# Reworked start-up of the first stage: weight transposes in the wide PSUM tensor, constant loads on another queue, and the b1 load and transpose moved into the pipeline

A Trainium2 kernel in raw Bass, reviewed for correctness before it was run.

## The reference

~~~python
import numpy as np
import jax
import jax.numpy as jnp
def _softmax(x, axis=-1):
    return jax.nn.softmax(x, axis=axis)
def _gelu(x):
    return jax.nn.gelu(x, approximate=True)
def _silu(x):
    return jax.nn.silu(x)
def _sigmoid(x):
    return jax.nn.sigmoid(x)
def _layernorm(x, axis=-1, eps=1e-05):
    m = jnp.mean(x, axis=axis, keepdims=True)
    v = jnp.var(x, axis=axis, keepdims=True)
    return (x - m) / jnp.sqrt(v + eps)
def _scatter_add(tgt, idx, src, axis=0):
    return tgt.at[idx].add(src)
def _segment_sum(src, seg, n):
    return jax.ops.segment_sum(src, seg, n)
kernel_name = 'mk_vit_tower_d1_tok_img1024_r4_af2d76'
def setup_inputs(seed: int=0):
    np.random.seed(seed)
    _w = jnp.asarray
    def _rec_inputs():
        import jax
        import jax.numpy as jnp
        _rk = jax.random.key(seed)
        x = -0.000125008 + 0.999885 * jax.random.normal(jax.random.fold_in(_rk, 1), (32, 4, 128, 256), jnp.float32)
        return x
    x = _rec_inputs()
    def _L0_tok_setup():
        import jax, jax.numpy as jnp
        import numpy as np
        key = jax.random.key(seed)
        k1, k2 = jax.random.split(key, 2)
        B, N, S, F = (16, 4, 128, 256)
        EMB = 256
        video_reps = jax.random.normal(k1, (B, N, S, F), dtype=jnp.float32)
        W = jax.random.normal(k2, (EMB, N * F), dtype=jnp.float32) * 0.02
        b = jnp.zeros((EMB,), dtype=jnp.float32)
        return {'video_reps': video_reps, 'W': W, 'b': b}
    _L0_tok_all = _L0_tok_setup()
    _L0_tok_in = {k: v for k, v in _L0_tok_all.items() if k in ('W', 'b')}
    del _L0_tok_all
    def _L0_attn_setup():
        import jax, jax.numpy as jnp
        import numpy as np
        D_MODEL = 256
        NUM_HEADS = 16
        D_K = D_MODEL // NUM_HEADS
        B, S = (4, 512)
        key = jax.random.key(seed)
        ks = jax.random.split(key, 9)
        s = 0.02
        return {'x': jax.random.normal(ks[0], (B, S, D_MODEL), dtype=jnp.float32), 'Wq': jax.random.normal(ks[1], (D_MODEL, D_MODEL), dtype=jnp.float32) * s, 'bq': jax.random.normal(ks[2], (D_MODEL,), dtype=jnp.float32) * s, 'Wk': jax.random.normal(ks[3], (D_MODEL, D_K), dtype=jnp.float32) * s, 'bk': jax.random.normal(ks[4], (D_K,), dtype=jnp.float32) * s, 'Wv': jax.random.normal(ks[5], (D_MODEL, D_K), dtype=jnp.float32) * s, 'bv': jax.random.normal(ks[6], (D_K,), dtype=jnp.float32) * s, 'Wo': jax.random.normal(ks[7], (D_MODEL, D_MODEL), dtype=jnp.float32) * s, 'bo': jax.random.normal(ks[8], (D_MODEL,), dtype=jnp.float32) * s}
    _L0_attn_all = _L0_attn_setup()
    _L0_attn_in = {k: v for k, v in _L0_attn_all.items() if k in ('Wq', 'bq', 'Wk', 'bk', 'Wv', 'bv', 'Wo', 'bo')}
    del _L0_attn_all
    def _L0_ffn_setup():
        import jax, jax.numpy as jnp
        import numpy as np
        D_MODEL = 256
        D_HIDDEN = 1024
        NUM_EXPERTS = 8
        B, T = (2, 512)
        key = jax.random.key(seed)
        ks = jax.random.split(key, 8)
        s = 0.02
        x = jax.random.normal(ks[0], (B, T, D_MODEL), dtype=jnp.float32)
        Wg = jax.random.normal(ks[1], (D_MODEL, NUM_EXPERTS), dtype=jnp.float32) * s
        bg = jnp.zeros((NUM_EXPERTS,), dtype=jnp.float32)
        W1 = jax.random.normal(ks[2], (NUM_EXPERTS, D_MODEL, D_HIDDEN), dtype=jnp.float32) * s
        b1 = jnp.zeros((NUM_EXPERTS, D_HIDDEN), dtype=jnp.float32)
        W2 = jax.random.normal(ks[3], (NUM_EXPERTS, D_HIDDEN, D_MODEL), dtype=jnp.float32) * s
        b2 = jnp.zeros((NUM_EXPERTS, D_MODEL), dtype=jnp.float32)
        return {'x': x, 'Wg': Wg, 'bg': bg, 'W1': W1, 'b1': b1, 'W2': W2, 'b2': b2}
    _L0_ffn_all = _L0_ffn_setup()
    _L0_ffn_in = {k: v for k, v in _L0_ffn_all.items() if k in ('Wg', 'bg', 'W1', 'b1', 'W2', 'b2')}
    del _L0_ffn_all
    return {'x': x, 'L0_tok_W': _L0_tok_in['W'], 'L0_tok_b': _L0_tok_in['b'], 'L0_attn_Wq': _L0_attn_in['Wq'], 'L0_attn_bq': _L0_attn_in['bq'], 'L0_attn_Wk': _L0_attn_in['Wk'], 'L0_attn_bk': _L0_attn_in['bk'], 'L0_attn_Wv': _L0_attn_in['Wv'], 'L0_attn_bv': _L0_attn_in['bv'], 'L0_attn_Wo': _L0_attn_in['Wo'], 'L0_attn_bo': _L0_attn_in['bo'], 'L0_ffn_Wg': _L0_ffn_in['Wg'], 'L0_ffn_bg': _L0_ffn_in['bg'], 'L0_ffn_W1': _L0_ffn_in['W1'], 'L0_ffn_b1': _L0_ffn_in['b1'], 'L0_ffn_W2': _L0_ffn_in['W2'], 'L0_ffn_b2': _L0_ffn_in['b2']}
def reference(x, L0_tok_W, L0_tok_b, L0_attn_Wq, L0_attn_bq, L0_attn_Wk, L0_attn_bk, L0_attn_Wv, L0_attn_bv, L0_attn_Wo, L0_attn_bo, L0_ffn_Wg, L0_ffn_bg, L0_ffn_W1, L0_ffn_b1, L0_ffn_W2, L0_ffn_b2):
    import jax
    import jax.numpy as jnp
    def _L0_tok_ref(video_reps, W, b):
        import jax, jax.numpy as jnp
        import numpy as np
        B, N, S, F = video_reps.shape
        base = video_reps[:, 0]
        others = video_reps[:, 1:]
        dots = jnp.einsum('bsf,bntf->bnst', base, others)
        n1 = jnp.linalg.norm(base, axis=-1)
        n2 = jnp.linalg.norm(others, axis=-1)
        sim = dots / n1[:, None, :, None] / n2[:, :, None, :]
        sim = jnp.nan_to_num(sim)
        aligned = jnp.einsum('bnst,bntf->bnsf', sim, others)
        feats = jnp.concatenate([base[:, None], aligned], axis=1)
        feats = jnp.moveaxis(feats, 1, 2).reshape(B, S, N * F)
        return feats @ W.T + b
    def _L0_attn_ref(x, Wq, bq, Wk, bk, Wv, bv, Wo, bo):
        import jax, jax.numpy as jnp
        import numpy as np
        D_MODEL = 256
        NUM_HEADS = 16
        D_K = D_MODEL // NUM_HEADS
        B, S = (4, 512)
        b, s, _ = x.shape
        Q = (x @ Wq + bq).reshape(b, s, NUM_HEADS, D_K)
        K = x @ Wk + bk
        V = x @ Wv + bv
        scale = 1.0 / jnp.sqrt(jnp.float32(D_K))
        scores = jnp.einsum('bqhd,bkd->bhqk', Q, K) * scale
        probs = jax.nn.softmax(scores, axis=-1)
        context = jnp.einsum('bhqk,bkd->bqhd', probs, V)
        context = context.reshape(b, s, D_MODEL)
        return context @ Wo + bo
    def _L0_ffn_ref(x, Wg, bg, W1, b1, W2, b2):
        import jax, jax.numpy as jnp
        import numpy as np
        D_MODEL = 256
        D_HIDDEN = 1024
        NUM_EXPERTS = 8
        B, T = (2, 512)
        gate_logits = jnp.einsum('btd,de->bte', x, Wg) + bg
        gate_scores = jax.nn.softmax(gate_logits, axis=-1)
        top1_idx = jnp.argmax(gate_scores, axis=-1)
        top1_mask = jax.nn.one_hot(top1_idx, NUM_EXPERTS, dtype=x.dtype)
        top1_weight = jnp.sum(gate_scores * top1_mask, axis=-1, keepdims=True)
        h = jax.nn.silu(jnp.einsum('btd,edh->bteh', x, W1) + b1)
        o = jnp.einsum('bteh,ehd->bted', h, W2) + b2
        y = jnp.sum(o * top1_mask[..., None], axis=2) * top1_weight
        return y
    h = _L0_tok_ref(x, L0_tok_W, L0_tok_b)
    h = h + _L0_attn_ref(_layernorm(h, axis=-1), L0_attn_Wq, L0_attn_bq, L0_attn_Wk, L0_attn_bk, L0_attn_Wv, L0_attn_bv, L0_attn_Wo, L0_attn_bo)
    h = h + _L0_ffn_ref(_layernorm(h, axis=-1), L0_ffn_Wg, L0_ffn_bg, L0_ffn_W1, L0_ffn_b1, L0_ffn_W2, L0_ffn_b2)
    return h
_drawn_inputs = setup_inputs
def setup_inputs(seed=0):
    import zlib
    import numpy as np
    out = dict(_drawn_inputs(seed))
    spreads = {'L0_tok_b': (0.0, 0.1),
     'L0_ffn_bg': (0.0, 0.32),
     'L0_ffn_b1': (0.0, 0.683),
     'L0_ffn_b2': (0.0, 0.1)}
    factors = {'L0_attn_Wq': 8.0,
     'L0_attn_bq': 8.0,
     'L0_attn_Wk': 8.0,
     'L0_attn_bk': 8.0,
     'L0_attn_bv': 4.735}
    for name, (base, spread) in spreads.items():
        noise = np.random.default_rng([zlib.crc32(name.encode()), seed]).standard_normal(out[name].shape)
        drawn = base * np.exp(spread * noise) if base else spread * noise
        out[name] = jnp.asarray(drawn.astype(out[name].dtype))
    for name, factor in factors.items():
        out[name] = (out[name] * factor).astype(out[name].dtype)
    return out
~~~

## The kernel before

This version passed the check below.

Parts that the change does not touch are left out, as marked.

~~~python
from contextlib import ExitStack
import concourse.bass as bass
from concourse import mybir
def wait(eng, sem, value):
    if not isinstance(value, int) or value > 0:
        eng.wait_ge(sem, value)
def wait_alone(eng, sem, value):
    if not isinstance(value, int):
        eng.wait_ge(sem, value)
        eng.nop(nofuse=True)
    elif value > 0:
        eng.wait_ge(sem, value)
def visit(i, u, lag, count):
    item, use, buf = 2 * i + (u - lag), i + (u - lag) // 2, (u - lag) % 2
    if isinstance(i, int) and not 0 <= item < count:
        return None
    return item, use, buf
def at_most(value, limit):
    return min(value, limit) if isinstance(value, int) else value
def run_steps(eng, count, lag, step):
    lead = lag + 2 + lag % 2
    for j in range(lead):
# ... lines 23 to 28 left out
def tower(nc, x, tok_W, tok_b, Wq, bq, Wk, bk, Wv, bv, Wo, bo, Wg, bg, W1, b1, W2, b2, out):
    fp32, bf16, i32 = mybir.dt.float32, mybir.dt.bfloat16, mybir.dt.int32
    fp32r = mybir.dt.float32r
    ALU, ACT, AX = mybir.AluOpType, mybir.ActivationFunctionType, mybir.AxisListType
    B, NV, P, F = x.shape
    E = tok_W.shape[0]
    DK = Wk.shape[1]
    HEADS = Wq.shape[1] // DK
    NE, _, HID = W1.shape
    KC = E // P
    HC = HID // P
    NO = NV - 1
    QKV = E + 2 * DK
    EPS = 1e-5
    TINY = 1e-37
    SCALE = DK ** -0.5
    TOKENS = B * P
    SUBS = 2
    SLOT_TOKENS = SUBS * P
    SLOTS = TOKENS // SLOT_TOKENS + NE - 1
    BLOCKS = SLOTS * SUBS
    FULL_SLOTS = TOKENS // SLOT_TOKENS
    TERMS = 6
    SROWS = TERMS * DK
    MPARTS = 2
    HB = HEADS // 4
    normed_rows = nc.dram_tensor("normed_rows", [TOKENS, E], fp32, kind="Internal").ap()
    residual_rows = nc.dram_tensor("residual_rows", [TOKENS, E], fp32, kind="Internal").ap()
    out_rows = out.rearrange("b s e -> (b s) e")
    ctx = ExitStack()
    with ctx:
        def sb(name, shape, dt=fp32):
            return ctx.enter_context(nc.sbuf_tensor(name, shape, dt))
        def pair(name, shape, dt=fp32):
            return [sb(f"{name}{k}", shape, dt) for k in range(2)]
        def sem(name):
            return ctx.enter_context(nc.semaphore(name))
        bank = [ctx.enter_context(nc.psum_tensor(f"bank{n}", [P, 512], fp32)) for n in range(4)]
        wide = ctx.enter_context(nc.psum_tensor("wide", [P, 4, 512], fp32))
        ident = sb("ident", [P, P])
        before = sb("before", [P, P], bf16)
        ones = sb("ones", [P, P], bf16)
        b1T = sb("b1T", [P, NE * HC])
        logits = sb("logits", [P, B, NE])
        row_id = sb("row_id", [P, BLOCKS], i32)
# ... lines 74 to 76 left out
        def sbf(name, shape, dt=fp32):
            return front.enter_context(nc.sbuf_tensor(name, shape, dt))
        identb = sbf("identb", [P, P], bf16)
        minus_half = sbf("minus_half", [P, NV])
        tok_bias = sbf("tok_bias", [P, E])
        qkv_w = sbf("qkv_w", [P, KC, QKV])
        qkv_w_hi, qkv_w_lo = sbf("qkv_w_hi", [P, KC, QKV], fp32r), sbf("qkv_w_lo", [P, KC, QKV], fp32r)
        qkv_bias = sbf("qkv_bias", [P, QKV])
        wo_w = sbf("wo_w", [P, KC, E])
        wo_bias = sbf("wo_bias", [P, E])
        gate_w = sbf("gate_w", [P, KC, NE])
        gate_bias = sbf("gate_bias", [P, NE])
        w0T_hi, w0T_lo = sbf("w0T_hi", [P, KC, E], fp32r), sbf("w0T_lo", [P, KC, E], fp32r)
        STRIDE = [1, 3, 4]
# ... lines 91 to 93 left out
        qkv_all = sbf("qkv_all", [P, B, QKV])
        def low_part(dst, src, hi_part):
            return nc.vector.tensor_tensor(dst, src, hi_part.bitcast(fp32), ALU.subtract)
        def split_products(acc, a_hi, a_lo, b_hi, b_lo, first, last):
            nc.tensor.matmul(acc, a_hi, b_hi, start=first, stop=False)
            nc.tensor.matmul(acc, a_hi, b_lo, start=False, stop=False)
            return nc.tensor.matmul(acc, a_lo, b_hi, start=False, stop=last)
        w_loaded, b1_loaded = [sem(f"w_loaded{n}") for n in range(NV)], sem("b1_loaded")
        gp_setup = sem("gp_setup")
        wT_ready, wT_hi_done, wT_copied = sem("wT_ready"), sem("wT_hi_done"), sem("wT_copied")
        qkv_w_in, qkv_w_hi_done, qkv_w_split = sem("qkv_w_in"), sem("qkv_w_hi_done"), sem("qkv_w_split")
        const_done, wo_bias_in = sem("const_done"), sem("wo_bias_in")
        part1 = ExitStack()
        def sb1(name, shape, dt=fp32):
            return part1.enter_context(nc.sbuf_tensor(name, shape, dt))
        xin = [sb1(f"xin{k}", [P, NV, F]) for k in range(2)]
        xT_hi = [sb1(f"xT_hi{k}", [P, NO, KC, P], fp32r) for k in range(2)]
        xT_lo = [sb1(f"xT_lo{k}", [P, NO, KC, P], fp32r) for k in range(2)]
        square = [sb1(f"square{k}", [P, NV, F]) for k in range(2)]
        norms2 = [sb1(f"norms2{k}", [P, NV]) for k in range(2)]
        inv_norm = [sb1(f"inv_norm{k}", [P, NV]) for k in range(2)]
        simT_hi = [sb1(f"simT_hi{k}", [P, NO, P], fp32r) for k in range(2)]
        simT_lo = [sb1(f"simT_lo{k}", [P, NO, P], fp32r) for k in range(2)]
# ... lines 117 to 125 left out
        xnT_lo = [sb1(f"xnT_lo{k}", [P, KC, P], fp32r) for k in range(2)]
        w_in = sb1("w_in", [P, E // P, NV * F])
        b1_in = sb1("b1_in", [NE * HC, P])
        x_loaded = [sem(f"x_loaded{k}") for k in range(2)]
        x01_ready, x01_hi_done, x01_lo_done = sem("x01_ready"), sem("x01_hi_done"), sem("x01_lo_done")
# ... lines 131 to 134 left out
        mix_ready, h_ready = sem("mix_ready"), sem("h_ready")
        bn_done, stats_ready = sem("bn_done"), sem("stats_ready")
        rstd1_done, shift1_done, xn_ready, hb_done = sem("rstd1_done"), sem("shift1_done"), sem("xn_ready"), sem("hb_done")
        xnT_ready, xnT_hi_done, xnT_lo_done = sem("xnT_ready"), sem("xnT_hi_done"), sem("xnT_lo_done")
        qkv_ready, qkv_stored = sem("qkv_ready"), sem("qkv_stored")
        x01_ps, x23_ps = bank[0], bank[1]
        base_ps, mix_ps = bank[2], bank[3]
        xn_ps = wide[:, 3, :]
        LAG1 = 3
        with nc.Block() as block:
            @block.sync
            def _(sp):
                for n in range(NV):
                    cols = slice(n * F, (n + 1) * F)
                    sp.dma_start(w_in[:, :, cols], tok_W[:, cols].rearrange("(a p) n -> p a n", p=P)).then_inc(w_loaded[n], 16)
                sp.dma_start(b1_in[:, :], b1.rearrange("e (c p) -> (e c) p", p=P)).then_inc(b1_loaded, 16)
                def step(i, u):
                    if v := visit(i, u, 0, B):
                        b, use, k = v
                        wait(sp, x23_ready, b - 1)
                        wait(sp, squares_done, b - 1)
                        sp.dma_start(xin[k][:, :, :], x[b].rearrange("n s f -> s n f")).then_inc(x_loaded[k], 16)
                run_steps(sp, B, 0, step)
            @block.gpsimd
            def _(gp):
                gp.memset(ident[:, :], 0.0).then_inc(gp_setup, 1)
                gp.memset(identb[:, :], 0.0).then_inc(gp_setup, 1)
                gp.memset(ones[:, :], 1.0).then_inc(gp_setup, 1)
                gp.memset(minus_half[:, :], -0.5).then_inc(gp_setup, 1)
                gp.wait_ge(gp_setup, 4)
                for t in (ident, identb):
                    gp.affine_select(out=t[:, :], in_=t[:, :], compare_op=ALU.not_equal, fill=1.0,
                                     base=0, pattern=[[-1, P]], channel_multiplier=1).then_inc(gp_setup, 1)
                gp.affine_select(out=before[:, :], in_=ones[:, :], compare_op=ALU.is_gt, fill=0.0,
                                 base=0, pattern=[[1, P]], channel_multiplier=-1).then_inc(gp_setup, 1)
                gp.dma_start(wo_bias[:, :], bo.partition_broadcast(P)).then_inc(wo_bias_in, 16)
                gp.wait_ge(wo_bias_in, 16)
                def step(i, u):
                    if v := visit(i, u, 2, B):
                        b, use, k = v
                        wait(gp, stats_ready, b + 1)
                        wait_alone(gp, xn_ready, b)
                        gp.tensor_scalar_add(ln_scale[:, 0:1], mean_var[k][:, 1:2], EPS).then_inc(rstd1_done, 1)
                        wait_alone(gp, rstd1_done, 2 * b + 1)
                        gp.tensor_tensor(ln_scale[:, 0:1], ln_scale[:, 0:1], minus_half[:, 0:1],
                                         ALU.pow).then_inc(rstd1_done, 1)
                        wait_alone(gp, rstd1_done, 2 * b + 2)
                        gp.tensor_scalar(ln_scale[:, 1:2], mean_var[k][:, 0:1], ln_scale[:, 0:1], -1.0,
                                         ALU.mult, ALU.mult).then_inc(shift1_done, 1)
                        wait(gp, shift1_done, b + 1)
                        wait_alone(gp, xnT_ready, b - 1)
                        gp.tensor_scalar(xn[k][:, :], h[k][:, :], ln_scale[:, 0:1], ln_scale[:, 1:2],
                                         ALU.mult, ALU.add).then_inc(xn_ready, 1)
                        gp.tensor_tensor(hb_all[:, b, :], h[k][:, :], wo_bias[:, :], ALU.add).then_inc(hb_done, 1)
                    if v := visit(i, u, 0, B):
                        b, use, k = v
                        wait(gp, squares_done, b + 1)
                        wait(gp, dots_lo_done, NO * (b - 1))
                        wait_alone(gp, h_ready, b - 1)
                        gp.tensor_scalar_max(norms2[k][:, :], norms2[k][:, :], TINY).then_inc(clamped, 1)
                        wait_alone(gp, clamped, b + 1)
                        gp.tensor_tensor(inv_norm[k][:, :], norms2[k][:, :], minus_half[:, :],
                                         ALU.pow).then_inc(inv_norm_ready, 1)
                run_steps(gp, B, LAG1, step)
            @block.tensor
            def _(pe):
                pe.wait_ge(gp_setup, 7)
                for n in range(NV):
                    pe.wait_ge(w_loaded[n], 16)
                    if n >= 2:
                        pe.wait_ge(wT_copied, n - 1)
                    for c in range(KC):
                        for a in range(E // P):
                            last = nc.tensor.transpose(bank[n % 2][:, (c * 2 + a) * P:(c * 2 + a + 1) * P],
                                                       w_in[:, a, n * F + c * P:n * F + (c + 1) * P], ident[:, :])
                    last.then_inc(wT_ready, 1)
                pe.wait_ge(b1_loaded, 16)
                nc.tensor.transpose(bank[2][:, 0:NE * HC], b1_in[:, :],
                                    ident[0:NE * HC, 0:NE * HC]).then_inc(wT_ready, 1)
                pe.wait_ge(wT_copied, NV + 1)
                def step(i, u):
                    if v := visit(i, u, 0, B):
                        b, use, k = v
                        pe.wait_ge(x_loaded[k], 16 * use + 16)
                        for half, ps, ready, copied in ((0, x01_ps, x01_ready, x01_lo_done),
                                                        (1, x23_ps, x23_ready, x23_lo_done)):
                            wait(pe, copied, b)
                            for n in range(2):
                                for c in range(KC):
                                    last = nc.tensor.transpose(ps[:, (n * KC + c) * P:(n * KC + c + 1) * P],
                                                               xin[k][:, 2 * half + n, c * P:(c + 1) * P], ident[:, :])
                            last.then_inc(ready, 1)
                    if v := visit(i, u, 2, B):
                        b, use, k = v
                        wait(pe, dots_lo_done, NO * b + NO)
                        wait(pe, h_ready, b)
                        for n in range(NO):
                            last = split_products(mix_ps[:, 0:E], simT_hi[k][:, n, :], simT_lo[k][:, n, :],
                                                  proj_hi[k][:, n, :], proj_lo[k][:, n, :], n == 0, n == NO - 1)
                        last.then_inc(mix_ready, 1)
                    if v := visit(i, u, 3, B):
                        b, use, k = v
                        wait(pe, xn_ready, b + 1)
                        wait(pe, qkv_stored, b)
                        for c in range(KC):
                            last = nc.tensor.transpose(xn_ps[:, c * P:(c + 1) * P], xn[k][:, c * P:(c + 1) * P],
                                                       ident[:, :])
                        last.then_inc(xnT_ready, 1)
                    if v := visit(i, u, 1, B):
                        b, use, k = v
                        wait(pe, x01_lo_done, b + 1)
                        wait(pe, x23_lo_done, b + 1)
                        for n in range(NO):
                            wait(pe, dots_lo_done, NO * (b - 1) + n + 1)
                            blocks = slice(0, 2 * STRIDE[n] + 1, STRIDE[n])
                            for c in range(KC):
                                last = split_products(wide[:, n, 0:3 * P], xT_hi[k][:, n, c, :], xT_lo[k][:, n, c, :],
                                                      moving_hi[k][:, c, blocks, :], moving_lo[k][:, c, blocks, :],
                                                      c == 0, c == KC - 1)
                            last.then_inc(dots_ready, 1)
                        wait(pe, base_copied, b)
                        for c in range(KC):
                            last = split_products(base_ps[:, 0:E], moving_hi[k][:, c, 0, :], moving_lo[k][:, c, 0, :],
                                                  w0T_hi[:, c, :], w0T_lo[:, c, :], c == 0, c == KC - 1)
                        last.then_inc(base_ready, 1)
                    if v := visit(i, u, 3, B):
                        b, use, k = v
                        wait(pe, xnT_lo_done, b + 1)
                        if isinstance(b, int):
                            pe.wait_ge(qkv_w_split, 1)
                        for c in range(KC):
                            last = split_products(xn_ps[:, 0:QKV], xnT_hi[k][:, c, :], xnT_lo[k][:, c, :],
                                                  qkv_w_hi[:, c, :], qkv_w_lo[:, c, :], c == 0, c == KC - 1)
                        last.then_inc(qkv_ready, 1)
                run_steps(pe, B, LAG1, step)
            @block.scalar
            def _(act):
                chunks = "(c p) n -> p c n"
                for dst, src in ((qkv_w[:, :, 0:E], Wq), (qkv_w[:, :, E:E + DK], Wk), (qkv_w[:, :, E + DK:], Wv)):
                    act.dma_start(dst, src.rearrange(chunks, p=P)).then_inc(qkv_w_in, 16)
                for dst, src in ((tok_bias[:, :], tok_b), (qkv_bias[:, 0:E], bq), (qkv_bias[:, E:E + DK], bk),
                                 (qkv_bias[:, E + DK:], bv), (gate_bias[:, :], bg)):
                    act.dma_start(dst, src.partition_broadcast(P)).then_inc(const_done, 16)
                for dst, src in ((wo_w[:, :, :], Wo), (gate_w[:, :, :], Wg)):
                    act.dma_start(dst, src.rearrange(chunks, p=P)).then_inc(const_done, 16)
                for n in range(NV):
                    act.wait_ge(wT_ready, n + 1)
                    src = bank[n % 2][:, :].rearrange("p (c a s) -> p c a s", c=KC, a=E // P)
                    if n == 0:
                        last = nc.scalar.copy(w0T_hi[:, :, :].rearrange("p c (a s) -> p c a s", s=P), src)
                    else:
                        blocks = slice(STRIDE[n - 1], 2 * STRIDE[n - 1] + 1, STRIDE[n - 1])
                        for k in range(2):
                            last = nc.scalar.copy(moving_hi[k][:, :, blocks, :], src)
                    last.then_inc(wT_hi_done, 1)
                def step(i, u):
                    if v := visit(i, u, 0, B):
                        b, use, k = v
                        wait(act, x01_ready, b + 1)
                        wait(act, base_ready, b - 1)
                        nc.scalar.copy(moving_hi[k][:, :, 0, :],
                                       x01_ps[:, 0:KC * P].rearrange("p (c s) -> p c s", c=KC))
                        nc.scalar.copy(xT_hi[k][:, 0, :, :],
# ... lines 298 to 301 left out
                    if v := visit(i, u, 3, B):
# ... lines 303 to 305 left out
                        nc.scalar.copy(xnT_hi[k][:, :, :],
                                       xn_ps[:, 0:KC * P].rearrange("p (c s) -> p c s", c=KC)).then_inc(xnT_hi_done, 1)
                        if isinstance(b, int) and b == 0:
                            act.wait_ge(qkv_w_in, 48)
                            nc.scalar.copy(qkv_w_hi[:, :, :], qkv_w[:, :, :]).then_inc(qkv_w_hi_done, 1)
                    if v := visit(i, u, 0, B):
                        b, use, k = v
                        act.wait_ge(x_loaded[k], 16 * use + 16)
                        wait(act, inv_norm_ready, b - 1)
                        for n in range(NV):
                            last = nc.scalar.activation(square[k][:, n, :], xin[k][:, n, :], ACT.Square,
                                                        accum_out=norms2[k][:, n:n + 1])
                        last.then_inc(squares_done, 1)
                    if v := visit(i, u, 1, B):
                        b, use, k = v
                        wait(act, inv_norm_ready, b + 1)
                        wait(act, mix_ready, b - 1)
                        for n in range(NO):
                            wait(act, dots_ready, NO * b + n + 1)
                            nc.scalar.activation(simT_hi[k][:, n, :], wide[:, n, 0:P], ACT.Copy,
                                                 scale=inv_norm[k][:, n + 1:n + 2])
                            nc.scalar.copy(proj_hi[k][:, n, :], wide[:, n, P:3 * P]).then_inc(dots_hi_done, 1)
                run_steps(act, B, LAG1, step)
            @block.vector
            def _(dve):
                for n in range(NV):
                    dve.wait_ge(wT_hi_done, n + 1)
                    src = bank[n % 2][:, :].rearrange("p (c a s) -> p c a s", c=KC, a=E // P)
                    if n == 0:
                        by_block = "p c (a s) -> p c a s"
                        last = low_part(w0T_lo[:, :, :].rearrange(by_block, s=P), src, w0T_hi[:, :, :].rearrange(by_block, s=P))
                    else:
                        blocks = slice(STRIDE[n - 1], 2 * STRIDE[n - 1] + 1, STRIDE[n - 1])
                        for k in range(2):
                            last = low_part(moving_lo[k][:, :, blocks, :], src, moving_hi[k][:, :, blocks, :])
                    last.then_inc(wT_copied, 1)
                dve.wait_ge(wT_ready, NV + 1)
                nc.vector.tensor_copy(b1T[:, :], bank[2][:, 0:NE * HC]).then_inc(wT_copied, 1)
                def step(i, u):
                    if v := visit(i, u, 0, B):
                        b, use, k = v
                        wait(dve, x01_hi_done, b + 1)
                        wait(dve, base_ready, b - 1)
                        low_part(moving_lo[k][:, :, 0, :], x01_ps[:, 0:KC * P].rearrange("p (c s) -> p c s", c=KC),
                                 moving_hi[k][:, :, 0, :])
                        low_part(xT_lo[k][:, 0, :, :], x01_ps[:, KC * P:2 * KC * P].rearrange("p (c s) -> p c s", c=KC),
                                 xT_hi[k][:, 0, :, :]).then_inc(x01_lo_done, 1)
                        wait(dve, x23_hi_done, b + 1)
                        low_part(xT_lo[k][:, 1:3, :, :], x23_ps[:, :].rearrange("p (n c s) -> p n c s", n=2, c=KC),
                                 xT_hi[k][:, 1:3, :, :]).then_inc(x23_lo_done, 1)
                    if v := visit(i, u, 2, B):
                        b, use, k = v
                        wait(dve, mix_ready, b + 1)
                        wait(dve, base_copied, b + 1)
                        wait(dve, xn_ready, b - 1)
                        wait(dve, hb_done, b - 1)
                        nc.vector.scalar_tensor_tensor(out=h[k][:, :], in0=mix_ps[:, 0:E], scalar=inv_norm[k][:, 0:1],
                                                       in1=base[k][:, :], op0=ALU.mult, op1=ALU.add).then_inc(h_ready, 1)
                        wait(dve, h_ready, b + 1)
                        nc.vector.bn_stats(bn[:, :], h[k][:, :]).then_inc(bn_done, 1)
                        wait_alone(dve, bn_done, b + 1)
                        nc.vector.bn_aggr(mean_var[k][:, :], bn[:, :]).then_inc(stats_ready, 1)
                    if v := visit(i, u, 3, B):
                        b, use, k = v
                        wait(dve, xnT_hi_done, b + 1)
                        wait(dve, qkv_ready, b - 1)
                        low_part(xnT_lo[k][:, :, :], xn_ps[:, 0:KC * P].rearrange("p (c s) -> p c s", c=KC),
                                 xnT_hi[k][:, :, :]).then_inc(xnT_lo_done, 1)
                        if isinstance(b, int) and b == 0:
                            dve.wait_ge(qkv_w_hi_done, 1)
                            low_part(qkv_w_lo[:, :, :], qkv_w[:, :, :], qkv_w_hi[:, :, :]).then_inc(qkv_w_split, 1)
                            dve.wait_ge(const_done, 16 * 7)
                    if v := visit(i, u, 1, B):
                        b, use, k = v
                        wait(dve, mix_ready, b - 1)
                        for n in range(NO):
                            wait(dve, dots_hi_done, NO * b + n + 1)
                            nc.vector.scalar_tensor_tensor(out=simT_lo[k][:, n, :], in0=wide[:, n, 0:P],
                                                           scalar=inv_norm[k][:, n + 1:n + 2],
                                                           in1=simT_hi[k][:, n, :].bitcast(fp32),
                                                           op0=ALU.mult, op1=ALU.subtract)
                            low_part(proj_lo[k][:, n, :], wide[:, n, P:3 * P], proj_hi[k][:, n, :]).then_inc(dots_lo_done, 1)
                        wait(dve, base_ready, b + 1)
                        if isinstance(b, int):
                            dve.wait_ge(const_done, 16 * 7)
                        nc.vector.tensor_tensor(base[k][:, :], base_ps[:, 0:E], tok_bias[:, :],
                                                ALU.add).then_inc(base_copied, 1)
                    if v := visit(i, u, 3, B):
                        b, use, k = v
                        wait(dve, qkv_ready, b + 1)
                        nc.vector.tensor_tensor(qkv_all[:, b, :], xn_ps[:, 0:QKV], qkv_bias[:, :],
                                                ALU.add).then_inc(qkv_stored, 1)
                run_steps(dve, B, LAG1, step)
        part1.close()
        part2 = ExitStack()
        def sb2(name, shape, dt=fp32):
            return [part2.enter_context(nc.sbuf_tensor(f"{name}{k}", shape, dt)) for k in range(2)]
        q_parts = sb2("q_parts", [P, HEADS, TERMS, DK], bf16)
        k_parts = sb2("k_parts", [P, TERMS, DK], bf16)
        q_rest = sb2("q_rest", [P, HEADS, DK])
        k_rest = sb2("k_rest", [P, DK])
        v_one = sb2("v_one", [P, 32])
        qT = sb2("qT", [SROWS + MPARTS, HEADS, P], bf16)
# ... lines 409 to 414 left out
        inv_sum = sb2("inv_sum", [P, HEADS])
        context = sb2("context", [P, HEADS, DK])
        contextT = sb2("contextT", [P, KC, P])
        row = sb2("row", [P, 2, E])
# ... lines 419 to 438 left out
        part2_const = sem("part2_const")
        q_ps = [bank[0][:, :].bitcast(bf16).rearrange("p (h s) -> p h s", s=P),
                bank[3][:, :].bitcast(bf16).rearrange("p (h s) -> p h s", s=P)]
        HH = HEADS // 2
        attn_ps, small_ps = bank[1], bank[2]
        small_bf = small_ps[:, :].bitcast(bf16)
        LAG2 = 5
        with nc.Block() as block:
            @block.sync
            def _(sp):
                def step(i, u):
                    if v := visit(i, u, 2, B):
                        b, use, k = v
                        wait_alone(sp, maxT_copied, b + 1)
                        wait(sp, sT_ready[1], b - 1)
                        for m in range(MPARTS):
                            sp.dma_start(qT[k][SROWS + m:SROWS + m + 1, :, :],
                                         max_T[k][m * HEADS:(m + 1) * HEADS, :]).then_inc(max_rows[k], 16)
                    if v := visit(i, u, 4, B):
                        b, use, k = v
                        wait(sp, h2_ready, b + 1)
                        sp.dma_start(residual_rows[bass.ds(b * P, P), :], row[k][:, 1, :]).then_inc(row_stored[k], 16)
                        wait(sp, xn2_ready, b + 1)
                        sp.dma_start(normed_rows[bass.ds(b * P, P), :], row[k][:, 0, :]).then_inc(row_stored[k], 16)
                run_steps(sp, B, LAG2, step)
            @block.gpsimd
            def _(gp):
                for k in range(2):
# ... lines 467 to 469 left out
                    gp.wait_ge(part2_const, 3 * k + 2)
                    gp.memset(v_one[k][:, DK:DK + 1], 1.0).then_inc(part2_const, 1)
                    gp.wait_ge(part2_const, 3 * k + 3)
                def step(i, u):
                    if v := visit(i, u, 0, B):
                        b, use, k = v
                        kb = qkv_all[:, b, E:E + DK]
                        k3 = lambda a, n: a.unsqueeze(1).broadcast_to([P, n, DK])
                        wait(gp, kT_ready, b - 1)
                        wait_alone(gp, k_ready, b - 1)
# ... lines 480 to 487 left out
                    if v := visit(i, u, 2, B):
                        b, use, k = v
                        wait_alone(gp, pv_ready, b - 1)
                        gp.tensor_copy(v_one[k][:, 0:DK], qkv_all[:, b, E + DK:]).then_inc(v_ready, 1)
                    if v := visit(i, u, 0, B):
                        b, use, k = v
                        qb = qkv_all[:, b, 0:E].rearrange("p (h d) -> p h d", d=DK)
                        wait(gp, q1_ready, b + 1)
                        wait_alone(gp, q_ready, b - 1)
# ... lines 497 to 514 left out
                for k in range(2):
                    gp.wait_ge(row_stored[k], 32 * (B // 2))
            @block.tensor
            def _(pe):
                pe.wait_ge(part2_const, 6)
                def q_transposes(half, b, k):
                    wait(pe, q_ready, b + 1)
                    wait(pe, qT_copied[half], b)
                    for n in range(HH):
                        last = nc.tensor.transpose(q_ps[half][0:SROWS, n, :],
                                                   q_parts[k][:, half * HH + n, :, :].rearrange("p t d -> p (t d)"), identb[:, :])
                    last.then_inc(qT_ready, 1)
# ... lines 527 to 629 left out
            def _(act):
                nc.scalar.preload_act_table(ACT.Exp)
                def exp_half(n, b, k):
                    wait(act, sT_ready[n], b + 1)
                    wait(act, pv_ready, b - 1)
                    nc.scalar.activation(probs[k][:, n * HH:(n + 1) * HH, :],
                                         wide[:, 2 * n:2 * n + 2, :].rearrange("p a (h s) -> p (a h) s", s=P),
                                         ACT.Exp, scale=SCALE).then_inc(exp_done[n], 1)
                def step(i, u):
                    if v := visit(i, u, 0, B):
                        b, use, k = v
                        wait(act, qT_ready, 2 * (b - 1))
                        nc.scalar.copy(q_parts[k][:, :, 0:3, :],
                                       qkv_all[:, b, 0:E].rearrange("p (h d) -> p h d", d=DK)
                                       .unsqueeze(2).broadcast_to([P, HEADS, 3, DK])).then_inc(q1_ready, 1)
                    if v := visit(i, u, 3, B):
                        b, use, k = v
# ... lines 647 to 664 left out
                    if v := visit(i, u, 0, B):
                        b, use, k = v
                        wait(act, q_rest_ready, b + 1)
                        nc.scalar.copy(q_parts[k][:, :, 3:5, :],
                                       q_rest[k][:, :, :].unsqueeze(2).broadcast_to([P, HEADS, 2, DK])).then_inc(q2_ready, 1)
                    if v := visit(i, u, 3, B):
                        b, use, k = v
# ... lines 672 to 685 left out
            def _(dve):
# ... lines 687 to 692 left out
                def step(i, u):
                    if v := visit(i, u, 4, B):
# ... lines 695 to 698 left out
                        nc.vector.reciprocal(inv_sum[k][:, :].rearrange("p (j n) -> p j n", j=4),
                                             pv[:, :, :, DK]).then_inc(inv_sum_ready, 1)
                        wait(dve, inv_sum_ready, b + 1)
                        nc.vector.tensor_tensor(context[k][:, :, :].rearrange("p (j n) d -> p j n d", j=4), pv[:, :, :, 0:DK],
# ... lines 703 to 783 left out
        PAIRS = HC // 2
# ... lines 785 to 820 left out
        VALUES = 3
# ... lines 822 to 834 left out
        GROUPS = 4
        GB = B // GROUPS
        with nc.Block() as block:
            @block.sync
            def _(sp):
                sp.wait_ge(slot_expert_ready, 1)
                def step(i, u):
                    if v := visit(i, u, 0, SLOTS):
                        s, use, k = v
                        e = sp.value_load(slot_expert[0:1, bass.ds(s, 1)], min_val=0, max_val=NE - 1)
                        wait(sp, w1_lo_ready, PAIRS * (s - 1))
                        sp.dma_start(w1_in[k][:, :, :], W1[e].rearrange("(c p) n -> p c n", p=P)).then_inc(w1_loaded[k], 16)
                        wait(sp, w2_lo_ready, W2_PARTS * (s - 1))
                        sp.dma_start(w2_in[k][:, :, :], W2[e].rearrange("(c p) n -> p c n", p=P)).then_inc(w2_loaded[k], 16)
                    if v := visit(i, u, 1, SLOTS):
                        s, use, k = v
                        e = sp.value_load(slot_expert[0:1, bass.ds(s, 1)], min_val=0, max_val=NE - 1)
                        wait(sp, plus_b2_ready, SUBS * (s - 1))
                        sp.dma_start(b2_rows[k][:, :], b2[e].partition_broadcast(P)).then_inc(b2_loaded[k], 16)
                run_steps(sp, SLOTS, 1, step)
            @block.gpsimd
            def _(gp):
# ... lines 857 to 876 left out
                gp.wait_ge(row_table_ready, 1)
                def gather(dst, table, ids_):
                    return gp.indirect_dma_start(out=dst, out_offset=None, in_=table,
                                                 in_offset=bass.IndirectOffsetOnAxis(ap=ids_[:, 0:1], axis=0),
# ... lines 881 to 911 left out
            def _(pe):
                flat = onehot[:, :, :].rearrange("p b e -> p (b e)")
                pe.wait_ge(onehot_ready, 1)
                nc.tensor.matmul(count_ps[:, 0:B * NE], ones[:, :], flat, start=True, stop=True).then_inc(ranks_ready, 1)
                nc.tensor.matmul(rank_ps[:, 0:B * NE], before[:, :], flat, start=True, stop=True).then_inc(ranks_ready, 1)
                for b in range(B):
                    if b % GB == 0:
# ... lines 919 to 923 left out
                last.then_inc(table_ready, 1)
                def down(s, k, m, chunks):
                    if chunks[0] == 0:
                        wait(pe, plus_b2_ready, SUBS * (s - 1) + m + 1)
# ... lines 928 to 968 left out
            def _(act):
                act.wait_ge(below_ready, 1)
                nc.scalar.activation(expd[:, :, :], below[:, :, :], ACT.Exp).then_inc(exp_ready, 1)
                nc.scalar.preload_act_table(ACT.Silu)
                def step(i, u):
# ... lines 974 to 1142 left out
_INS = ["x", "L0_tok_W", "L0_tok_b", "L0_attn_Wq", "L0_attn_bq", "L0_attn_Wk", "L0_attn_bk", "L0_attn_Wv",
        "L0_attn_bv", "L0_attn_Wo", "L0_attn_bo", "L0_ffn_Wg", "L0_ffn_bg", "L0_ffn_W1", "L0_ffn_b1",
        "L0_ffn_W2", "L0_ffn_b2"]
def kernel(**inputs):
# ... lines 1147 to 1151 left out
    for name in _INS:
        a = np.ascontiguousarray(inputs[name])
        arrays[f"in_{name}"] = a
        args.append(nc.dram_tensor(f"in_{name}", a.shape, mybir.dt.from_np(a.dtype), kind="ExternalInput").ap())
    batch, _, tokens, _ = arrays["in_x"].shape
    embed = arrays["in_L0_tok_W"].shape[0]
    out = nc.dram_tensor("out", (batch, tokens, embed), mybir.dt.float32, kind="ExternalOutput").ap()
# ... lines 1159 to 1161 left out
~~~

## The change

The change shortens the serial prologue of the first stage. All four transposed blocks of `tok_W` get their own bank of `wide`, so the tensor engine no longer waits for evacuation between them and can start on the x transposes at once. The constant loads move from the scalar queue to the gpsimd queue. The `b1` load is issued behind the first x tiles, and its transpose goes through `mix_ps` just before the first mix product. Activation tables are preloaded where the scalar engine would otherwise wait.

~~~diff
--- before.py
+++ after.py
@@ -146,10 +146,11 @@
             def _(sp):
                 for n in range(NV):
                     cols = slice(n * F, (n + 1) * F)
                     sp.dma_start(w_in[:, :, cols], tok_W[:, cols].rearrange("(a p) n -> p a n", p=P)).then_inc(w_loaded[n], 16)
-                sp.dma_start(b1_in[:, :], b1.rearrange("e (c p) -> (e c) p", p=P)).then_inc(b1_loaded, 16)
-                def step(i, u):
+                def step(i, u):
+                    if isinstance(i, int) and (i, u) == (1, 0):
+                        sp.dma_start(b1_in[:, :], b1.rearrange("e (c p) -> (e c) p", p=P)).then_inc(b1_loaded, 16)
                     if v := visit(i, u, 0, B):
                         b, use, k = v
                         wait(sp, x23_ready, b - 1)
                         wait(sp, squares_done, b - 1)
@@ -166,9 +167,15 @@
                     gp.affine_select(out=t[:, :], in_=t[:, :], compare_op=ALU.not_equal, fill=1.0,
                                      base=0, pattern=[[-1, P]], channel_multiplier=1).then_inc(gp_setup, 1)
                 gp.affine_select(out=before[:, :], in_=ones[:, :], compare_op=ALU.is_gt, fill=0.0,
                                  base=0, pattern=[[1, P]], channel_multiplier=-1).then_inc(gp_setup, 1)
+                for dst, src in ((tok_bias[:, :], tok_b), (qkv_bias[:, 0:E], bq), (qkv_bias[:, E:E + DK], bk),
+                                 (qkv_bias[:, E + DK:], bv)):
+                    gp.dma_start(dst, src.partition_broadcast(P)).then_inc(const_done, 16)
                 gp.dma_start(wo_bias[:, :], bo.partition_broadcast(P)).then_inc(wo_bias_in, 16)
+                gp.dma_start(gate_bias[:, :], bg.partition_broadcast(P)).then_inc(const_done, 16)
+                for dst, src in ((wo_w[:, :, :], Wo), (gate_w[:, :, :], Wg)):
+                    gp.dma_start(dst, src.rearrange("(c p) n -> p c n", p=P)).then_inc(const_done, 16)
                 gp.wait_ge(wo_bias_in, 16)
                 def step(i, u):
                     if v := visit(i, u, 2, B):
                         b, use, k = v
@@ -200,19 +207,13 @@
             def _(pe):
                 pe.wait_ge(gp_setup, 7)
                 for n in range(NV):
                     pe.wait_ge(w_loaded[n], 16)
-                    if n >= 2:
-                        pe.wait_ge(wT_copied, n - 1)
                     for c in range(KC):
                         for a in range(E // P):
-                            last = nc.tensor.transpose(bank[n % 2][:, (c * 2 + a) * P:(c * 2 + a + 1) * P],
+                            last = nc.tensor.transpose(wide[:, n, (c * 2 + a) * P:(c * 2 + a + 1) * P],
                                                        w_in[:, a, n * F + c * P:n * F + (c + 1) * P], ident[:, :])
                     last.then_inc(wT_ready, 1)
-                pe.wait_ge(b1_loaded, 16)
-                nc.tensor.transpose(bank[2][:, 0:NE * HC], b1_in[:, :],
-                                    ident[0:NE * HC, 0:NE * HC]).then_inc(wT_ready, 1)
-                pe.wait_ge(wT_copied, NV + 1)
                 def step(i, u):
                     if v := visit(i, u, 0, B):
                         b, use, k = v
                         pe.wait_ge(x_loaded[k], 16 * use + 16)
@@ -227,8 +228,13 @@
                     if v := visit(i, u, 2, B):
                         b, use, k = v
                         wait(pe, dots_lo_done, NO * b + NO)
                         wait(pe, h_ready, b)
+                        if isinstance(b, int) and b == 0:
+                            pe.wait_ge(b1_loaded, 16)
+                            nc.tensor.transpose(mix_ps[:, 0:NE * HC], b1_in[:, :],
+                                                ident[0:NE * HC, 0:NE * HC]).then_inc(wT_ready, 1)
+                            pe.wait_ge(wT_copied, NV + 1)
                         for n in range(NO):
                             last = split_products(mix_ps[:, 0:E], simT_hi[k][:, n, :], simT_lo[k][:, n, :],
                                                   proj_hi[k][:, n, :], proj_lo[k][:, n, :], n == 0, n == NO - 1)
                         last.then_inc(mix_ready, 1)
@@ -243,8 +249,10 @@
                     if v := visit(i, u, 1, B):
                         b, use, k = v
                         wait(pe, x01_lo_done, b + 1)
                         wait(pe, x23_lo_done, b + 1)
+                        if isinstance(b, int) and b == 0:
+                            pe.wait_ge(wT_copied, NV)
                         for n in range(NO):
                             wait(pe, dots_lo_done, NO * (b - 1) + n + 1)
                             blocks = slice(0, 2 * STRIDE[n] + 1, STRIDE[n])
                             for c in range(KC):
@@ -268,19 +276,14 @@
                         last.then_inc(qkv_ready, 1)
                 run_steps(pe, B, LAG1, step)
             @block.scalar
             def _(act):
-                chunks = "(c p) n -> p c n"
                 for dst, src in ((qkv_w[:, :, 0:E], Wq), (qkv_w[:, :, E:E + DK], Wk), (qkv_w[:, :, E + DK:], Wv)):
-                    act.dma_start(dst, src.rearrange(chunks, p=P)).then_inc(qkv_w_in, 16)
-                for dst, src in ((tok_bias[:, :], tok_b), (qkv_bias[:, 0:E], bq), (qkv_bias[:, E:E + DK], bk),
-                                 (qkv_bias[:, E + DK:], bv), (gate_bias[:, :], bg)):
-                    act.dma_start(dst, src.partition_broadcast(P)).then_inc(const_done, 16)
-                for dst, src in ((wo_w[:, :, :], Wo), (gate_w[:, :, :], Wg)):
-                    act.dma_start(dst, src.rearrange(chunks, p=P)).then_inc(const_done, 16)
+                    act.dma_start(dst, src.rearrange("(c p) n -> p c n", p=P)).then_inc(qkv_w_in, 16)
+                nc.scalar.preload_act_table(ACT.Square)
                 for n in range(NV):
                     act.wait_ge(wT_ready, n + 1)
-                    src = bank[n % 2][:, :].rearrange("p (c a s) -> p c a s", c=KC, a=E // P)
+                    src = wide[:, n, :].rearrange("p (c a s) -> p c a s", c=KC, a=E // P)
                     if n == 0:
                         last = nc.scalar.copy(w0T_hi[:, :, :].rearrange("p c (a s) -> p c a s", s=P), src)
                     else:
                         blocks = slice(STRIDE[n - 1], 2 * STRIDE[n - 1] + 1, STRIDE[n - 1])
@@ -325,23 +328,22 @@
                             nc.scalar.activation(simT_hi[k][:, n, :], wide[:, n, 0:P], ACT.Copy,
                                                  scale=inv_norm[k][:, n + 1:n + 2])
                             nc.scalar.copy(proj_hi[k][:, n, :], wide[:, n, P:3 * P]).then_inc(dots_hi_done, 1)
                 run_steps(act, B, LAG1, step)
+                nc.scalar.preload_act_table(ACT.Exp)
             @block.vector
             def _(dve):
                 for n in range(NV):
                     dve.wait_ge(wT_hi_done, n + 1)
-                    src = bank[n % 2][:, :].rearrange("p (c a s) -> p c a s", c=KC, a=E // P)
+                    src = wide[:, n, :].rearrange("p (c a s) -> p c a s", c=KC, a=E // P)
                     if n == 0:
                         by_block = "p c (a s) -> p c a s"
                         last = low_part(w0T_lo[:, :, :].rearrange(by_block, s=P), src, w0T_hi[:, :, :].rearrange(by_block, s=P))
                     else:
                         blocks = slice(STRIDE[n - 1], 2 * STRIDE[n - 1] + 1, STRIDE[n - 1])
                         for k in range(2):
                             last = low_part(moving_lo[k][:, :, blocks, :], src, moving_hi[k][:, :, blocks, :])
                     last.then_inc(wT_copied, 1)
-                dve.wait_ge(wT_ready, NV + 1)
-                nc.vector.tensor_copy(b1T[:, :], bank[2][:, 0:NE * HC]).then_inc(wT_copied, 1)
                 def step(i, u):
                     if v := visit(i, u, 0, B):
                         b, use, k = v
                         wait(dve, x01_hi_done, b + 1)
@@ -354,8 +356,11 @@
                         low_part(xT_lo[k][:, 1:3, :, :], x23_ps[:, :].rearrange("p (n c s) -> p n c s", n=2, c=KC),
                                  xT_hi[k][:, 1:3, :, :]).then_inc(x23_lo_done, 1)
                     if v := visit(i, u, 2, B):
                         b, use, k = v
+                        if isinstance(b, int) and b == 0:
+                            dve.wait_ge(wT_ready, NV + 1)
+                            nc.vector.tensor_copy(b1T[:, :], mix_ps[:, 0:NE * HC]).then_inc(wT_copied, 1)
                         wait(dve, mix_ready, b + 1)
                         wait(dve, base_copied, b + 1)
                         wait(dve, xn_ready, b - 1)
                         wait(dve, hb_done, b - 1)
~~~

## The check

The check is the build for the chip, then a run in the instruction-level simulator with its race detector on. The run must end, and the outputs must be finite and agree with the reference within bounds. The ways it can end:

A. it passes
B. a data race: two accesses to the same memory (SBUF, PSUM or DRAM) that nothing orders, a PSUM bank conflict among them
C. a semaphore race: a wait that different increments can meet, or an increment or clear that is not ordered with a wait and can change what the wait sees
D. deadlock or hang: instructions wait on each other for ever, whether the build finds the cycle, the simulator stops, or the run times out
E. NaN or inf turns up in an output or on the way
F. wrong values: finite, but they differ from the reference by more than the check allows
G. a read of memory that was never written or still holds another tile's data, or an access out of bounds
H. the build refuses the kernel: no space, an operand or instruction that the hardware rules do not allow, or a check of the builder such as low-precision accumulation
I. the chip stops the program with an error

## The review, before the run

**Weight transposes in `wide`.** PE writes `wide[:, n, :]` for n = 0..3, one bank each. ACT reads bank n after `wT_ready >= n + 1`, and DVE reads it after `wT_hi_done >= n + 1`. No two engines share a bank at one time. The next writers are the dots (banks 0..2) and `xn_ps` (bank 3). The new `pe.wait_ge(wT_copied, NV)` at lag 1, b = 0 precedes both in PE order. This wait also covers `moving_*` and `w0T_*`, because DVE finishes each piece after ACT. Safe.

**x transposes before `wT_copied`.** They use `bank[0]` and `bank[1]`, which the weights no longer touch. Safe.

**Constants on the gpsimd queue.** Four biases, then `gate_bias`, `wo_w` and `gate_w`, make seven DMAs of 16 on `const_done`. That matches `16 * 7`. `wo_bias` keeps its own semaphore. `qkv_w_in` still gets 3 × 16 = 48. Safe.

**b1 through `mix_ps`.** At b = 0 PE transposes into bank 3 and raises `wT_ready` to 5. DVE waits for `NV + 1` = 5, copies `b1T` and raises `wT_copied` to 5. PE waits for 5 before the first mix product. DVE does this copy before it waits for `mix_ready`, so the handshake itself has no cycle. Bank 3 has no earlier user, and `base_ps` is bank 2. Safe, provided that `b1_loaded` ever rises.

**Who raises `b1_loaded`.** This place deserves the least trust. The only DMA is now guarded by `isinstance(i, int) and (i, u) == (1, 0)` inside the sync engine's `step`. That engine calls `run_steps(sp, B, 0, step)`. With lag 0, `lead = lag + 2 + lag % 2` is 2, so `for j in range(lead)` covers only j = 0 and 1.

By the arithmetic of `visit`, these are the static steps (0, 0) and (0, 1). Item 2, which would be (1, 0), is the first trip of the run-time loop. There `i` is a register value and not a Python int. The helpers `wait`, `wait_alone` and `visit` all test for exactly that case. Any static tail would be near i = 16. The guard is therefore never true while the program is built, and no b1 DMA is emitted.

The body of `run_steps` is partly hidden. However, the value of `lead` is visible, and a full Python unroll would make those type tests pointless.

The other engines use lag 3, so their lead is 6. For them (1, 0) is a static step, and `if isinstance(i, int) and b == 0` at lag 2 does fire there. PE thus has `pe.wait_ge(b1_loaded, 16)` against a semaphore that stays at 0.

**How far the run gets.**
- PE stops at j = 2, after the x transposes of item 2.
- DVE stops at `dve.wait_ge(wT_ready, NV + 1)` with the semaphore at 4.
- Gpsimd stops at `stats_ready >= 1`.
- ACT stops in lag 1, b = 1, at `dots_ready >= 4` with 3 given.
- SP loads x up to item 4 and then waits for `x23_ready >= 4` with 3 given.

All five engines are stuck. The unwritten `b1_in` is never read, because the wait stands in front of the transpose, so no NaN or uninitialised read comes first.

**Other points.** `preload_act_table` affects only table residency. Removing the name `chunks` is harmless in the shown code, since both uses were replaced. DMA shapes are unchanged. Numerics are unchanged.

Chances: A 7%, B 3%, C 1%, D 84%, E 1%, F 1%, G 1%, H 2%, I 0%.

Forecast: D.

## The result

The version deadlocked.

~~~text
DeadlockException: Deadlock detected!
simulate(): machine quiescent with 37 timeline(s) still parked — deadlock:
  core 0 I-1165: parked on SemWait { wait: SyncWait { sync_type: semaphore, id: 106, ant_name: Some("wT_ready"), wait_mode: sem_ge_imm, wait_value: Some(5), wait_reg: None }, receive_overhead_ns: 7 }
  core 0 I-1167: parked on DeviceAcquire { device: Engine { engine: DVE, component: WAIT_STAGE }, role: OTHER, parts: DeviceParts { mask: 65535, mode: 0 } }
  core 0 I-117: parked on SemWait { wait: SyncWait { sync_type: semaphore, id: 133, ant_name: Some("stats_ready"), wait_mode: sem_ge_imm, wait_value: Some(1), wait_reg: None }, receive_overhead_ns: 35 }
  core 0 I-119: parked on DeviceAcquire { device: Engine { engine: Pool, component: WAIT_STAGE }, role: OTHER, parts: DeviceParts { mask: 65535, mode: 0 } }
  core 0 I-121: parked on DeviceAcquire { device: Engine { engine: Pool, component: WAIT_STAGE }, role: OTHER, parts: DeviceParts { mask: 65535, mode: 0 } }
  core 0 I-123: parked on DeviceAcquire { device: Engine { engine: Pool, component: WAIT_STAGE }, role: OTHER, parts: DeviceParts { mask: 65535, mode: 0 } }
  core 0 I-124: parked on DeviceAcquire { device: Engine { engine: Pool, component: WAIT_STAGE }, role: OTHER, parts: DeviceParts { mask: 65535, mode: 0 } }
  core 0 I-127: parked on DeviceAcquire { device: Engine { engine: Pool, component: WAIT_STAGE }, role: OTHER, parts: DeviceParts { mask: 65535, mode: 0 } }
  core 0 I-379: parked on DeviceAcquire { device: Engine { engine: PE, component: WAIT_STAGE }, role: OTHER, parts: DeviceParts { mask: 65535, mode: 0 } }
  core 0 I-379: parked on SemWait { wait: SyncWait { sync_type: semaphore, id: 104, ant_name: Some("b1_loaded"), wait_mode: sem_ge_imm, wait_value: Some(16), wait_reg: None }, receive_overhead_ns: 29 }
  core 0 I-381: parked on DeviceAcquire { device: Engine { engine: PE, component: WAIT_STAGE }, role: OTHER, parts: DeviceParts { mask: 65535, mode: 0 } }
  core 0 I-382: parked on DeviceAcquire { device: Engine { engine: PE, component: WAIT_STAGE }, role: OTHER, parts: DeviceParts { mask: 65535, mode: 0 } }
  core 0 I-383: parked on DeviceAcquire { device: Engine { engine: PE, component: WAIT_STAGE }, role: OTHER, parts: DeviceParts { mask: 65535, mode: 0 } }
  core 0 I-384: parked on DeviceAcquire { device: Engine { engine: PE, component: WAIT_STAGE }, role: OTHER, parts: DeviceParts { mask: 65535, mode: 0 } }
  core 0 I-385: parked on DeviceAcquire { device: Engine { engine: PE, component: WAIT_STAGE }, role: OTHER, parts: DeviceParts { mask: 65535, mode: 0 } }
[cut]
~~~

## The repair

A later version passed the same check. Against the failing version:

~~~diff
--- before.py
+++ after.py
@@ -142,25 +142,25 @@
         xn_ps = wide[:, 3, :]
         LAG1 = 3
         with nc.Block() as block:
             @block.sync
             def _(sp):
                 for n in range(NV):
                     cols = slice(n * F, (n + 1) * F)
                     sp.dma_start(w_in[:, :, cols], tok_W[:, cols].rearrange("(a p) n -> p a n", p=P)).then_inc(w_loaded[n], 16)
                 def step(i, u):
-                    if isinstance(i, int) and (i, u) == (1, 0):
-                        sp.dma_start(b1_in[:, :], b1.rearrange("e (c p) -> (e c) p", p=P)).then_inc(b1_loaded, 16)
                     if v := visit(i, u, 0, B):
                         b, use, k = v
                         wait(sp, x23_ready, b - 1)
                         wait(sp, squares_done, b - 1)
                         sp.dma_start(xin[k][:, :, :], x[b].rearrange("n s f -> s n f")).then_inc(x_loaded[k], 16)
+                    if isinstance(i, int) and (i, u) == (0, 1):
+                        sp.dma_start(b1_in[:, :], b1.rearrange("e (c p) -> (e c) p", p=P)).then_inc(b1_loaded, 16)
                 run_steps(sp, B, 0, step)
             @block.gpsimd
             def _(gp):
                 gp.memset(ident[:, :], 0.0).then_inc(gp_setup, 1)
                 gp.memset(identb[:, :], 0.0).then_inc(gp_setup, 1)
                 gp.memset(ones[:, :], 1.0).then_inc(gp_setup, 1)
                 gp.memset(minus_half[:, :], -0.5).then_inc(gp_setup, 1)
                 gp.wait_ge(gp_setup, 4)
                 for t in (ident, identb):
~~~

## Which parts matter

Each of these was run through the same check:

- only the part of the repair at lines 151 to 152 (from `if isinstance(i, int) and (i, u) == (1, 0):`) of the failing version: deadlocked, as before
- only the part of the repair at lines 158 to 158 (from `run_steps(sp, B, 0, step)`) of the failing version: passed the check

## Why

**Cause.** The change moves the only load of `b1_in` into the sync engine's `step`, under `if isinstance(i, int) and (i, u) == (1, 0):`. The sync engine runs that step through `run_steps(sp, B, 0, step)`.

In `run_steps`, `lead = lag + 2 + lag % 2`. With lag 0 this gives 2, so `for j in range(lead)` yields two static steps, j = 0 and 1. By the numbering in `visit` these are (0, 0) and (0, 1), which handle items 0 and 1. Step (1, 0), item 2, falls to the run-time loop, where `i` is no Python int. The guard is false whenever it is evaluated, no DMA is emitted, and nothing ever increments `b1_loaded`.

The engines that need the data run with lag 3, so their lead is 6. For them (1, 0) is a static step. At lag 2 `visit` gives item 2·1 + (0 − 2) = 0 there, so their `isinstance(b, int) and b == 0` blocks are emitted.

**How the message comes about, in code order.**
- PE executes `pe.wait_ge(b1_loaded, 16)`. In its program this stands before the transpose that gives the fifth `wT_ready`, and before the mix products. The report shows `b1_loaded`, wait value 16.
- DVE executes `dve.wait_ge(wT_ready, NV + 1)` before its copy to `b1T` and before it can raise `stats_ready`. PE has given four increments, one per weight block. The report shows `wT_ready`, wait value 5.
- Gpsimd at lag 2, b = 0 executes `wait(gp, stats_ready, b + 1)`. The report shows `stats_ready`, wait value 1.

So gpsimd waits for DVE, DVE waits for PE, and PE waits for a DMA that is not in the program. The root is a missing producer rather than a cycle. The `WAIT_STAGE` entries in the printed part of the message are on DVE, Pool and PE, the same three engines that hold the printed semaphore waits.

**The repair.** Its effective part adds the load under `(i, u) == (0, 1)`, after the x load of that step. (0, 1) is the second of the two static steps, so the DMA is emitted. It is item 1, whose waits are for `b - 1` = 0, and `wait` emits nothing for 0. The load is therefore issued before the sync engine's first semaphore wait in this block and cannot be held up by PE. `b1_loaded` reaches 16, and the three waits resolve in turn.

The runs of the parts decide this. The new lines alone passed the check. Removing the old guarded lines alone deadlocked as before. That removal only clears dead code: with the new lines present, the old guard can stay and the check still passes.

This cures the fault, because the data is really loaded and its semaphore raised. The rest of the change (transposes in `wide`, constants on the gpsimd queue, table preloads, b1 through `mix_ps`) was left as it was and passed with the repair.

**Not settled.** The body of `run_steps` is only partly printed, so the mapping of j to (i, u) is inferred from `visit`, from `lead` and from the outcome of the runs. The message is cut, so it does not show where the sync and scalar engines stood.

## On a chip

Yes, it would hang on a chip as well (not run), because the emitted program holds a wait on `b1_loaded` with no instruction that increments it. This rests on the code; the Trainium skill, page "Debugging Trainium Hangs", also names an unsatisfiable semaphore wait as a usual cause of kernel hangs.

## The review in hindsight

The review was right in both letter and cause. The deciding step was to ask who raises `b1_loaded`, and then to put the sync engine's own lag into `lead = lag + 2 + lag % 2`: "With lag 0 ... is 2, so `for j in range(lead)` covers only j = 0 and 1." It then compared this with the lead of 6 on the engines that wait, which explains why the wait is emitted while the load is not.

It said that `run_steps` is partly hidden and gave its reason for expecting a run-time loop. The visible part of the message confirms the stopping places it named for PE, DVE and gpsimd. Those it gave for the scalar and sync engines are neither confirmed nor contradicted, since the list is cut. It also placed the wait before the transpose, which correctly ruled out an uninitialised read as the first failure. No real flaw stands out.

## What to carry to other kernels

When a one-time instruction is put into a software-pipelined step behind a test on a static trip number, work out which trips are static for that engine's own lag. A trip that is unrolled on one engine can be a run-time trip on another, and the instruction then vanishes without any error at build time. For every wait that a change moves or adds, find the increment in the instructions that are really emitted, not only in the source text.
